# A change to a kernel

A Trainium2 kernel in raw Bass. Each change is traced through the code before it is run; then its result is given, and at the end why.

## The inputs

From the reference program:

~~~python
kernel_name = 'mk_decoder_postln_d4_seqx_r8_a9c818'
~~~

The reference program's inputs, by name, type and shape:

~~~text
x: float32 [16, 64, 128]
ctx_1024: float32 [16, 64, 128]
mask_BxSx1_ff1: float32 [16, 64, 1]
mask_BxS2_bk0: bool [16, 64]
mask_SxS2_bk1: bool [64, 64]
mask_Bx1xSxS2_ik1: int32 [16, 1, 64, 64]
L0_attn_Wq_w: float32 [128, 128]
L0_attn_Wq_b: float32 [128]
L0_attn_Wk_w: float32 [128, 128]
L0_attn_Wk_b: float32 [128]
L0_attn_Wv_w: float32 [128, 128]
L0_attn_Wv_b: float32 [128]
L0_attn_Wo_w: float32 [128, 128]
L0_attn_Wo_b: float32 [128]
L0_attn_Ww_w: float32 [16, 128]
L0_attn_Ww_b: float32 [16]
L0_attn_Wr_w: float32 [16, 128]
L0_attn_Wr_b: float32 [16]
L0_xattn_WQ: float32 [128, 128]
L0_xattn_bQ: float32 [128]
L0_xattn_WK: float32 [128, 128]
L0_xattn_bK: float32 [128]
L0_xattn_WV: float32 [128, 128]
L0_xattn_bV: float32 [128]
L0_xattn_WO: float32 [128, 128]
L0_xattn_bO: float32 [128]
L0_ffn_wqkv: float32 [2, 128, 1536]
L0_ffn_q_scale: float32 [2, 64]
L0_ffn_k_scale: float32 [2, 64]
L0_ffn_wo: float32 [2, 512, 128]
L0_ffn_ln_g: float32 [2, 128]
L0_ffn_ln_b: float32 [2, 128]
L0_ffn_w1: float32 [2, 128, 682]
L0_ffn_b1: float32 [2, 682]
L0_ffn_w2: float32 [2, 341, 128]
L0_ffn_b2: float32 [2, 128]
L1_attn_W_qkv: float32 [384, 128]
L1_xattn_Wq: float32 [128, 128]
L1_xattn_bq: float32 [128]
L1_xattn_Wk: float32 [128, 128]
L1_xattn_bk: float32 [128]
L1_xattn_Wv: float32 [128, 128]
L1_xattn_bv: float32 [128]
L1_xattn_Wo: float32 [128, 128]
L1_xattn_bo: float32 [128]
L1_ffn_scores: float32 [512, 8]
L1_ffn_expert_weights: float32 [512, 2]
L1_ffn_top_experts: int32 [512, 2]
L1_ffn_w1: float32 [128, 1024]
L1_ffn_w2: float32 [1024, 128]
L2_attn_W_in: float32 [128, 128]
L2_attn_b_in: float32 [128]
L2_attn_W_out: float32 [128, 128]
L2_attn_b_out: float32 [128]
L2_attn_decay: float32 []
L2_attn_mix: float32 []
L2_xattn_Wqkv: float32 [128, 384]
L2_xattn_bqkv: float32 [384]
L2_xattn_Wo: float32 [128, 128]
L2_xattn_bo: float32 [128]
L2_ffn_w_router: float32 [16, 128]
L2_ffn_gate_up_proj: float32 [16, 128, 512]
L2_ffn_down_proj: float32 [16, 256, 128]
L2_ffn_w_gate: float32 [256, 128]
L2_ffn_w_up: float32 [256, 128]
L2_ffn_w_down: float32 [128, 256]
L3_attn_W_q: float32 [128, 128]
L3_attn_W_k: float32 [128, 128]
L3_attn_W_v: float32 [128, 128]
L3_attn_W_o: float32 [128, 128]
L3_attn_b_o: float32 [128]
L3_attn_rel_emb: float32 [511, 8]
L3_xattn_Wq: float32 [128, 128]
L3_xattn_Wk: float32 [128, 128]
L3_xattn_Wv: float32 [128, 128]
L3_xattn_Wo: float32 [128, 128]
L3_ffn_Wg: float32 [8, 128]
L3_ffn_W1: float32 [8, 128, 512]
L3_ffn_b1: float32 [8, 512]
L3_ffn_W2: float32 [8, 512, 128]
L3_ffn_b2: float32 [8, 128]
~~~

## The kernel

This version passes the check below. Parts that the changes do not touch are left out, as marked.

~~~python
from contextlib import ExitStack
import numpy as np
import concourse.bass as bass
from concourse import mybir
ALU = mybir.AluOpType
ACT = mybir.ActivationFunctionType
F32 = mybir.dt.float32
I32 = mybir.dt.int32
U8 = mybir.dt.uint8
BF16 = mybir.dt.bfloat16
AX = mybir.AxisListType
P = 128
B, S = 16, 64
TOK = B * S
HALF = TOK // 2
NB = HALF // S
NT = HALF // P
HID = int(P * 4 * 2 / 3)
CH = [(0, 128), (128, 128), (256, HID - 256)]
EPS = 1e-5
BIG = 3e38
NE2, NF2 = 16, 256
NE3, NF3 = 8, 512
ATT = ["x0", "a1", "x1", "x2", "a3", "x3"]
FIRST = [("Aw", 416), ("Ab", 416), ("ident", 128), ("blocks", 128), ("seq_of", 8), ("neghalf", 1)]
REST = [("Ao", 128), ("Abo", 128), ("fold", 64), ("par16", 2), ("par32", 2), ("pair16", 8), ("pair32", 16),
# ... lines 27 to 34 left out
REST += [("ema.in", 128), ("ema.out", 128), ("ema.bin", 1), ("ema.bout", 128),
         ("decay", 1), ("mix", 1), ("e2.r", 16), ("e2.g", 256), ("e2.u", 256), ("e2.d", 256),
         ("e3.r", 8), ("e3.b1", 32), ("e3.b2", 128), ("rel", 64)]
EARLY = []
for _l in range(2):
    EARLY += [(f"f{_l}.wqkv", 1536), (f"f{_l}.wo", 512), (f"f{_l}.w1", 2 * HID), (f"f{_l}.w2", 384)]
EARLY += [("g.w1", 1024), ("g.w2", 1024)]
def columns(names):
    at, n = {}, 0
    for name, w in names:
        at[name] = (n, w)
        n += w
    return at, n
class Tally:
    def __init__(self):
        self.count = {}
    def __call__(self, sem, n=1):
        self.count[id(sem)] = self.count.get(id(sem), 0) + n
        return self.count[id(sem)]
    def now(self, sem):
        return self.count.get(id(sem), 0)
ATT_STEPS = {"project": 0, "scores": 1.01, "turn": 2.02, "values": 3.03, "fold": 4.04, "residual": 5.05, "finish": 6.06}
REL_STEPS = {"project": 0, "rel": 1.01, "scores": 3.02, "turn": 4.03, "values": 5.04, "fold": 6.05, "residual": 7.06, "finish": 8.07}
TAIL_STEPS = {"back": 0, "residual": 1, "finish": 2}
STRIDE = 1
GAP = 2
EMA_STEPS = {"mix": 0, "inner": 1.01, "back": 2.02, "residual": 3.03, "finish": 4.04}
SHIFT = {}
def chain_order(stages, engine):
    plan, start = [], 0
    for k, name in enumerate(stages):
        steps = (REL_STEPS if name == "a3" else ATT_STEPS if name in ATT else EMA_STEPS if name == "ema" else
                 TAIL_STEPS)
        subs = 2 if name == "x2" else 1
        for u in range(subs * NT):
            for step, after in steps.items():
                if step in ("fold", "residual", "finish") and u % subs != subs - 1:
                    continue
                plan.append((start + STRIDE * u + after + SHIFT.get((engine, step), 0), k, u, name, step))
        start += max(STRIDE * (subs - 1) + steps["finish"] + GAP, 0)
    for _, _, u, name, step in sorted(plan):
        subs = 2 if name == "x2" else 1
        yield name, step, u, u // subs, u % subs
def lagged(steps, n):
    for i in range(n + len(steps)):
        for lag, step in sorted(enumerate(steps), key=lambda s: s[1] != "rotate"):
            if 0 <= i - lag < n:
                yield step, i - lag
LOCAL = ["rotate", "turn_qk", "scores", "soft", "turn", "values", "out", "shift", "stats", "norm"]
MIX0 = ["project", "scale", "state", "mix"]
def decoder(nc, small, early, xperm, xtok, ctxT, mrow, mcol, mtok, pad_rows, att_rows, ik_rows, exw,
            gup, down, e3w1, e3w2, out):
# ... lines 87 to 89 left out
    scratch = nc.dram_tensor("rel_scratch", (NB, P * 512), F32, kind="Internal")
    with ExitStack() as ctx:
        def sb(name, shape, dt=F32):
            return ctx.enter_context(nc.sbuf_tensor(name, shape, dt))
        def sem(name):
            return ctx.enter_context(nc.semaphore(name))
        W = sb("W", [P, width])
        big = sb("big", [P, ewidth + NT * 1024])
        pairs = sb("pairs", [P, 8, HALF])
        X = sb("X", [P, NT, P])
        X1 = sb("X1", [P, NT, P])
        XB = sb("XB", [P, NT, P])
        XT = sb("XT", [P, HALF])
        HT = sb("HT", [P, NB, S])
        CT = sb("CT", [P, HALF])
        Q = sb("Q", [P, NB, 2, S])
        VX = sb("VX", [P, NT, 8, 34])
# ... lines 107 to 112 left out
        ON = sb("ON", [P, NT, 2, P])
# ... lines 114 to 132 left out
        YF = sb("YF", [P, HALF])
        G = sb("G", [P, 4, HALF])
# ... lines 135 to 146 left out
        QM = sb("QM", [P, 4, 2, 2, S])
        PM = sb("PM", [P, 4, 2, P])
        HS = sb("HS", [P, 2, 2, S])
        ss = sb("ss", [P, NT, 16])
        rn = sb("rn", [P, NT, 16])
        def w(name, a=0, b=None):
            o, n = at[name]
            return W[:, o + a:o + (n if b is None else b)]
        def early_w(name, a=0, b=None):
            o, n = eat[name]
            return big[:, o + a:o + (n if b is None else b)]
        M1, M2 = pairs[:, 0:4, :], pairs[:, 4:8, :]
        RAW = big[:, ewidth:ewidth + NT * 1024].rearrange("p (t i n) -> p t i n", t=NT, i=2)
        KT = [pT[:, 1, 0:4, :], pT[:, 1, 4:8, :]]
# ... lines 161 to 163 left out
        VS = G
        RB = [QM[:, 0:2].rearrange("p a b c q -> p (a b c q)"), QM[:, 2:4].rearrange("p a b c q -> p (a b c q)"),
              PM[:, 0:2].rearrange("p a b q -> p (a b q)"), PM[:, 2:4].rearrange("p a b q -> p (a b q)")]
        def room(a, n, pattern, **k):
            return big[:, a:a + n].rearrange(pattern, **k)
        XP = big[:, 0:HALF]
        Z = room(512, 832, "p (j n) -> p j n", j=2)
        SQ = room(1536, 512, "p (j n) -> p j n", j=2)
        RN = room(2048, 64, "p (j n) -> p j n", j=2)
        SS = room(2112, 64, "p (j n) -> p j n", j=2)
        SG = room(2176, 64, "p (j n) -> p j n", j=2)
        QK = room(2304, 512, "p (j n) -> p j n", j=2)
        VW = room(2816, 256, "p (j n) -> p j n", j=2)
        VJ = room(3072, 2048, "p (j s n) -> p j s n", j=2, s=8)
        AM = room(5120, 2048, "p (j s n) -> p j s n", j=2, s=8)
# ... lines 179 to 183 left out
        bank = [ctx.enter_context(nc.psum_tensor(f"bank{i}", [P, 512], F32)) for i in range(8)]
        S0, S1, T0, T1, F0, F1, OB, YB = bank
# ... lines 186 to 194 left out
        def tsem(name):
            q = sem(name)
            turn_sems.append(q)
            return q
# ... lines 199 to 237 left out
        BIASED = ("a0", "x0", "x1", "ema", "x2", "a3")
        LAST_NORM = 12 * NT
        def tile(ap, t):
            return ap[:, t * P:(t + 1) * P]
        def PR(t):
            return pr[:, t % 2, 0:4, :, :].rearrange("p h b k -> p (h b k)")
        def keys(u):
            return pairs[:, :, (u % 4) * P:(u % 4 + 1) * P]
        def bc(ap, shape, dim):
            return ap.unsqueeze(dim).to_broadcast(shape)
# ... lines 248 to 250 left out
            def next_turn(used=turn_sems):
                sp.wait_ge(turn_done, 4)
                for q in used:
                    sp.sem_clear(q)
                for q in (go_pe, go_act, go_dve, go_pool):
                    sp.sem_inc(q, 1)
# ... lines 257 to 310 left out
        def _(pe):
            due = Tally()
            hold = {}
            def fill(b, used_by):
                if b in hold:
                    pe.wait_ge(*hold[b])
                hold[b] = (used_by, due(used_by))
                return bank[b]
            def end_of_turn():
                pe.drain().then_inc(turn_done, 1)
                pe.wait_ge(go_pe, 1)
                pe.sem_clear(go_pe)
                hold.clear()
                due.count.clear()
# ... lines 325 to 327 left out
            with pe.Fori(0, 2):
                pe.wait_ge(xp_in, 16)
                for step, g in lagged(MIX0, 4):
                    j = g % 2
                    if step == "project":
                        ps = fill(j, z_ready)
                        mm(ps[:, 0:416], tile(XP, g), w("Aw"), start=True, stop=True).then_inc(proj_full, 1)
                    if step == "state":
                        pe.wait_ge(qk_ready, due(qk_ready))
                        pe.transpose(fill(2, qT_ready)[:, 0:P], QK[:, j, 0:P], ident).then_inc(qT_full, 1)
                        pe.wait_ge(vj_ready, due(vj_ready))
                        for h in range(2):
                            mm(fill(4 + h, am_ready)[:, :], QK[:, j, P:2 * P],
                               VJ[:, j, 4 * h:4 * h + 4, :].rearrange("p s n -> p (s n)"),
                               start=True, stop=True).then_inc(state_full, 1)
                    if step == "mix":
                        pe.wait_ge(am_ready, 2 * g + 2)
                        pe.wait_ge(qT_ready, g + 1)
                        ps = fill(6, ot_stored)
                        for c in range(8):
                            last = mm(ps[:, 16 * c:16 * c + 16], AM[:, j, c, :], QTp[:, j, 16 * c:16 * c + 16],
                                      start=True, stop=True)
                        last.then_inc(mix_full, 1)
                end_of_turn()
            def x_to_features(src, t):
                pe.transpose(fill(5, xt_ready)[:, 0:P], src[:, t, :], ident).then_inc(x_turned, 1)
            def chain(*stages):
                at_ = {}
                for name, step, u, t, s_ in chain_order(stages, "pe"):
                    a = att.get(name)
                    if a:
                        wide = a["heads"] == 16
                        V, blk = (VX, 34) if wide else (VX32, 18)
                        src = CT if a["ctx"] else XT
                    if step == "inner":
                        pe.wait_ge(inp_ready, due(inp_ready))
                        mm(fill(4, act_ready)[:, 0:P], w("ema.in"), tile(YF, t), start=True, stop=True).then_inc(up_full, 1)
                    if step == "back":
                        ps = fill(7, y_used)
                        if name == "a0":
                            mm(ps[:, 0:P], tile(OTh, t), w("Ao"), start=True, stop=True).then_inc(y_full, 1)
                        elif name == "ema":
                            pe.wait_ge(ema_ready, due(ema_ready))
                            mm(ps[:, 0:P], tile(G[:, 1, :], t), w("ema.out"), start=True, stop=True).then_inc(y_full, 1)
                        else:
                            pe.transpose(ps[:, 0:P], tile(YF, t), ident).then_inc(y_full, 1)
                    if step == "project":
                        if name == "x0" and t == 0:
                            pe.wait_ge(ctx_in, 16)
                        pe.wait_ge(xt_ready, at_["x", t])
                        mm(fill(5, k_split)[:, 0:P], w(f"{name}.k"), tile(src, t), start=True, stop=True).then_inc(k_full, 1)
                        at_["k", u] = due.now(k_split)
                        if s_ == 0:
                            ps = fill(4, qv_split)
                            mm(ps[:, 0:P], tile(src, t), w(f"{name}.v"), start=True, stop=True)
                            mm(ps[:, P:2 * P], w(f"{name}.q"), tile(XT, t), start=True, stop=True).then_inc(qv_full, 1)
                            at_["q", t] = due.now(qv_split)
                    if step == "rel":
                        pe.wait_ge(qv_split, at_["q", t])
                        for b in range(2):
                            mm(fill(6 + b, rel_ready)[:, :], Q[:, 2 * t + b, :, :].rearrange("p c q -> p (c q)"),
                               relp[:, :, :].rearrange("p h k -> p (h k)"), start=True, stop=True).then_inc(rel_full, 1)
                    if step == "scores":
                        pe.wait_ge(qv_split, at_["q", t])
                        pe.wait_ge(k_split, at_["k", u])
                        freed = {None: centered, "rel": rel_added}.get(a["mask"], capped)
                        for b in range(2):
                            mm(fill(b, freed)[:, :].rearrange("p (h k) -> p h k", h=8),
                               Q[:, 2 * t + b, :, :].rearrange("p c q -> p (c q)"),
                               keys(u)[:, :, b * S:(b + 1) * S], start=True, stop=True).then_inc(scored, 1)
                    if step == "turn":
                        pe.wait_ge(exped, due(exped, 2))
                        for h in range(2):
                            ps = fill(2 + h, pt_ready)
                            for p in range(4):
                                last = pe.transpose(tile(ps, p), pr[:, u % 2, 4 * h + p, :, :].rearrange(
                                    "p b k -> p (b k)"), ident)
                            last.then_inc(turned, 1)
                        at_["p", u] = due.now(pt_ready)
                    if step == "values":
                        pe.wait_ge(pt_ready, at_["p", u])
                        ps = fill(6, on_ready)
                        for p in range(8):
# ... lines 411 to 414 left out
                    if step == "fold":
                        pe.wait_ge(on_ready, at_["on", t])
                        ps = fill(4, o_ready)
                        for b in range(2):
# ... lines 419 to 421 left out
                    if step == "residual" and a:
                        pe.wait_ge(o_ready, at_["o", t])
                        mm(fill(7, y_used)[:, 0:P], oT[:, t % 2, :], w(f"{name}.o"), start=True, stop=True).then_inc(y_full, 1)
                    if step == "finish":
# ... lines 426 to 428 left out
            def first_ffn(l):
                pe.wait_ge(f0_in if l == 0 else f1_in, 16)
                o = {}
                for t in range(NT):
                    pe.wait_ge(xt_ready, due.now(xt_ready) - (NT - 1 - t))
                    h = HT[:, 2 * t:2 * t + 2, :].rearrange("p b k -> p (b k)")
                    for i in range(2):
# ... lines 436 to 440 left out
                for step, t in lagged(LOCAL, NT):
# ... lines 442 to 485 left out
                    if step == "shift":
                        pe.wait_ge(x1_ready, o["x", t])
                        pe.transpose(fill(3, hs_ready)[:, 0:P], X1[:, t, :], ident).then_inc(shifted, 1)
                        o["s", t] = due.now(hs_ready)
                    if step == "stats":
                        pe.wait_ge(hs_ready, o["s", t])
                        pe.transpose(fill(3, back_used)[:, 0:P], HS[:, t % 2, :, :].rearrange("p b k -> p (b k)"),
                                     ident).then_inc(restored, 1)
                    if step == "norm":
                        pe.wait_ge(hn_ready, due(hn_ready))
                        pe.transpose(fill(3, h2_ready)[:, 0:P], res[:, t % 2, :], ident).then_inc(normed, 1)
                pe.wait_ge(h2_ready, due.now(h2_ready))
                due(exped, NT)
                def up(c):
                    a, n = CH[c]
                    for i, b in enumerate((4, 5)):
                        ps = fill(b, h_ready if i == 0 else act_ready)
                        mm(ps[0:n, :], early_w(f"f{l}.w1", i * HID + a, i * HID + a + n), XT[:, :],
                           start=True, stop=True).then_inc(up_full, 1)
                def down_(c):
                    _, n = CH[c]
                    pe.wait_ge(h_ready, due.now(h_ready) - (min(c + 1, 2) - c))
                    ps = fill(6, yf_ready) if c == 0 else OB
                    last = mm(ps[:, :], early_w(f"f{l}.w2", c * P, (c + 1) * P)[0:n, :], sm[0:n, c, :],
                              start=(c == 0), stop=(c == 2))
                    if c == 2:
                        last.then_inc(down_full, 1)
# ... lines 513 to 517 left out
                down_(2)
                pe.wait_ge(yf_ready, due.now(yf_ready))
                if l == 1:
                    return
                for step, t in lagged(["back", "residual"], NT):
                    if step == "back":
                        pe.transpose(fill(7, x1_ready)[:, 0:P], tile(YF, t), ident).then_inc(y_full, 1)
                        o["x", t] = due.now(x1_ready)
                    if step == "residual":
                        pe.wait_ge(x1_ready, o["x", t])
                        x_to_features(XB, t)
            def gelu_ffn():
                pe.wait_ge(g_in, 16)
                pe.wait_ge(*hold[5])
                for c in range(9):
                    if c < 8:
                        mm(fill(4 + c % 2, act_ready)[:, :], early_w("g.w1", c * P, (c + 1) * P), XT[:, :],
                           start=True, stop=True).then_inc(up_full, 1)
                    if c >= 1:
                        pe.wait_ge(act_ready, due.now(act_ready) - (1 if c < 8 else 0))
                        ps = fill(6, yf_ready) if c == 1 else OB
                        last = mm(ps[:, :], early_w("g.w2", (c - 1) * P, c * P), G[:, (c - 1) % 4, :],
                                  start=(c == 1), stop=(c == 8))
                last.then_inc(down_full, 1)
                pe.wait_ge(yf_ready, due.now(yf_ready))
            def logits(name, n):
                pe.wait_ge(*hold[5])
                ps = fill(6, lg_ready)
                for t in range(NT):
                    last = mm(ps[:, t * n:(t + 1) * n], tile(XT, t), w(name), start=True, stop=True)
                last.then_inc(logit_full, 1)
            def top1_ffn():
                logits("e2.r", NE2)
                h_at, up_at = {}, {}
                def up(k):
                    if k == 0:
                        rhs = XT[:, :]
                    else:
                        pe.wait_ge(xe_ready, k)
                        rhs = G[:, k % 2, :]
                    for c in range(2):
                        for i, b in enumerate((4 + c, 2 + c)):
# ... lines 560 to 562 left out
                            mm(ps[:, :], lhs, rhs, start=True, stop=True).then_inc(up_full, 1)
                    h_at[k] = due.now(h_ready)
                def choose(k):
                    mm(fill(0, xe_ready)[:, :], pick[:, k - 1, :], oneT[:, :], start=True,
                       stop=True).then_inc(picked, 1)
                def down_(k):
                    pe.wait_ge(h_ready, h_at[k])
                    for c in range(2):
                        first, stop = (k == 0 and c == 0), (k == NE2 and c == 1)
                        ps = fill(6, yf_ready) if first else OB
                        lhs = w("e2.d", c * P, (c + 1) * P) if k == 0 else dn_w[:, k - 1, c, :]
                        last = mm(ps[:, :], lhs, sm[:, 2 * (k % 2) + c, :], start=first, stop=stop)
                    if k == NE2:
                        last.then_inc(down_full, 1)
                up(0)
                down_(0)
                pe.wait_ge(one_ready, due(one_ready))
                ps = fill(1, choice_ready)
                for t in range(NT):
                    last = pe.transpose(ps[0:NE2, t * P:(t + 1) * P], one[:, t, :], ident)
                last.then_inc(choice_full, 1)
                pe.wait_ge(xs_ready, due(xs_ready))
                for t in range(NT):
                    x_to_features(XB, t)
                pe.wait_ge(*hold[1])
                pe.wait_ge(e2_in, 16 * 12)
                choose(1)
                for k in range(1, NE2 + 1):
                    up(k)
                    if k < NE2:
                        choose(k + 1)
                    if k >= 2:
                        down_(k - 1)
                down_(NE2)
                pe.wait_ge(yf_ready, due.now(yf_ready))
            def top2_ffn():
                logits("e3.r", NE3)
                act_at = {}
                def up(e):
                    for c in range(4):
                        mm(fill(4 + c % 2, act_ready)[:, :], w1_w[:, e, c * P:(c + 1) * P], XT[:, :],
                           start=True, stop=True).then_inc(up_full, 1)
                    act_at[e] = due.now(act_ready)
                def down_(e):
                    pe.wait_ge(act_ready, act_at[e])
                    h = G if e % 2 == 0 else sm
                    ps = fill(2 + e % 2, o3_used)
                    for t in range(NT):
                        for c in range(4):
                            last = mm(tile(ps, t), tile(h[:, c, :], t), w2_w[:, e, c, :],
                                      start=(c == 0), stop=(c == 3))
                    last.then_inc(o3_full, 1)
# ... lines 615 to 620 left out
                last.then_inc(gate_full, 1)
                pe.wait_ge(*hold[0])
                ps = fill(1, acc_ready)
                for t in range(NT):
# ... lines 625 to 647 left out
        def _(act):
            due = Tally()
            def end_of_turn():
                act.drain().then_inc(turn_done, 1)
                act.wait_ge(go_act, 1)
                act.sem_clear(go_act)
                due.count.clear()
            def inverse_roots(dst, src):
                act.wait_ge(ss_ready, due(ss_ready))
                act.activation(src, src, ACT.Ln).then_inc(act_link, 1)
                act.wait_ge(act_link, due(act_link))
                act.activation(dst, src, ACT.Exp, scale=-0.5).then_inc(rn_ready, 1)
            act.wait_ge(first_in, 16)
            with act.Fori(0, 2) as it:
                for step, g in lagged(MIX0, 4):
                    j = g % 2
                    if step == "project":
                        act.wait_ge(z_ready, g + 1)
                        act.activation(SQ[:, j, :], Z[:, j, 0:256], ACT.Square).then_inc(sq_ready, 1)
                        act.activation(SG[:, j, :], Z[:, j, 384:416], ACT.Exp, scale=-1.0).then_inc(sig_ready, 1)
                        inverse_roots(RN[:, j, :], SS[:, j, :])
                    if step == "state":
                        act.wait_ge(qT_full, g + 1)
                        act.copy(QTp[:, j, :], T0[:, 0:P]).then_inc(qT_ready, 1)
                    if step == "mix":
                        act.wait_ge(mix_full, g + 1)
                        act.copy(OTall[:, :, bass.ds(it * 32 + g * 8, 8)],
                                 OB[:, 0:P].rearrange("p (j i) -> p i j", i=16)).then_inc(ot_stored, 1)
                end_of_turn()
            def stream_out(t, shifted_too):
                act.wait_ge(x_turned, due(x_turned))
                if shifted_too:
                    src = F1[:, 0:P].rearrange("p (b k) -> p b k", b=2)
                    act.copy(HT[0:S, 2 * t:2 * t + 2, :], src[0:S])
                    act.copy(HT[S:P, 2 * t:2 * t + 2, 1:S], src[S:P, :, 0:S - 1]).then_inc(xt_ready, 1)
                else:
                    act.copy(tile(XT, t), F1[:, 0:P]).then_inc(xt_ready, 1)
            def chain(*stages):
                for name, step, u, t, s_ in chain_order(stages, "act"):
                    a = att.get(name)
                    if step == "inner":
                        act.wait_ge(up_full, due(up_full))
                        act.activation(tile(G[:, 0, :], t), F0[:, 0:P], ACT.Relu, bias=w("ema.bin")).then_inc(act_ready, 1)
                    if step == "project":
                        act.wait_ge(k_full, due(k_full))
                        pair = w("pair16") if a["heads"] == 16 else w("pair32")
                        for p in range(8):
                            g = 8 * s_ + p
                            last = act.activation(keys(u)[:, p, :], F1[:, 0:P], ACT.Identity,
                                                  bias=bkm[:, a["i"], g:g + 1], scale=pair[:, g:g + 1])
                        last.then_inc(k_split, 1)
                    if step == "rel":
                        for b in (2 * t, 2 * t + 1):
                            act.wait_ge(rel_full, b + 1)
                            if b >= 4:
                                act.wait_ge(rel_stored[b % 2], 16 * ((b - 4) // 2 + 1))
                            act.copy(G[:, b % 4, :], bank[6 + b % 2][:, :]).then_inc(rel_ready, 1)
                    if step == "scores":
                        ready = centered if a["mask"] is None else pcentered
                        due(scored, 2)
                        for b in range(2):
                            act.wait_ge(ready, due(ready))
                            act.activation(pr[:, u % 2, :, b, :],
                                           sm[:, 2 * (u % 2) + b, :].rearrange("p (h k) -> p h k", h=8),
                                           ACT.Exp, scale=a["scale"]).then_inc(exped, 1)
                    if step == "turn":
                        for h in range(2):
                            act.wait_ge(turned, due(turned))
                            act.copy(pT[:, u % 2, 4 * h:4 * h + 4, :],
                                     bank[2 + h][:, :].rearrange("p (h n) -> p h n", h=4)).then_inc(pt_ready, 1)
                    if step == "fold":
                        act.wait_ge(folded, due(folded))
                        act.copy(oT[:, t % 2, :], F0[:, 0:P]).then_inc(o_ready, 1)
                    if step == "finish":
                        stream_out(t, name == "x0")
            def output(bias=None):
                act.wait_ge(down_full, due(down_full))
                if bias is None:
                    act.copy(YF[:, :], OB[:, :]).then_inc(yf_ready, 1)
                else:
                    act.activation(YF[:, :], OB[:, :], ACT.Identity, bias=bias).then_inc(yf_ready, 1)
            def first_ffn(l):
                for t in range(NT):
                    for i in range(2):
# ... lines 732 to 735 left out
                        act.activation(sm[:, u % 4, :], bank[4 * (1 - t % 2) + i][:, :], ACT.Square).then_inc(squared, 1)
                        act.copy(RAW[:, t, i, :], bank[4 * (1 - t % 2) + i][:, :]).then_inc(raw_ready, 1)
                    act.wait_ge(v2_full, due(v2_full))
                    act.copy(VS[:, t, :], bank[6 + t % 2][:, :]).then_inc(v2_ready, 1)
                inverse_roots(rn[:, :, :], ss[:, :, :])
                if l == 0:
                    act.wait_ge(zeroed, 2)
                for step, t in lagged(LOCAL, NT):
                    if step == "turn_qk":
# ... lines 745 to 752 left out
                        act.wait_ge(rot_full, due(rot_full))
                        act.copy(KT[t % 2], T1[:, :].rearrange("p (a n) -> p a n", a=4)).then_inc(kt_ready, 1)
                    if step == "scores":
                        if t >= 2:
                            act.wait_ge(turned, due.now(turned) + 1)
                        act.wait_ge(pcentered, due(pcentered))
                        act.activation(PR(t), sm[:, t % 2, :], ACT.Exp,
# ... lines 760 to 777 left out
                    if step == "shift":
                        act.wait_ge(shifted, due(shifted))
                        src = T1[:, 0:P].rearrange("p (b k) -> p b k", b=2)
                        act.copy(HS[0:S, t % 2, :, :], src[0:S])
                        act.copy(HS[S:P, t % 2, :, 1:S], src[S:P, :, 0:S - 1]).then_inc(hs_ready, 1)
                    if step == "norm":
                        act.wait_ge(normed, due(normed))
# ... lines 785 to 796 left out
            def gelu_ffn():
                for c in range(8):
                    act.wait_ge(up_full, due(up_full))
                    act.activation(G[:, c % 4, :], bank[4 + c % 2][:, :], ACT.Gelu_apprx_tanh).then_inc(act_ready, 1)
                output()
            def top1_ffn():
                def gates(k):
                    for c in range(2):
                        act.wait_ge(up_full, due(up_full))
                        act.activation(sm[:, 2 * (k % 2) + c, :], bank[4 + c][:, :], ACT.Silu).then_inc(act_ready, 1)
                        due(up_full)
                act.wait_ge(lg_ready, due(lg_ready))
                act.activation(sig[:, :, :], lg[:, :, :], ACT.Sigmoid).then_inc(sig_ready, 1)
                gates(0)
                act.wait_ge(choice_full, due(choice_full))
                act.copy(oneT[:, :], S1[0:NE2, :]).then_inc(choice_ready, 1)
                for t in range(NT):
                    act.wait_ge(x_turned, due(x_turned))
                    act.copy(HT[:, 2 * t:2 * t + 2, :].rearrange("p b k -> p (b k)"), F1[:, 0:P]).then_inc(xt_ready, 1)
                for k in range(1, NE2 + 1):
                    gates(k)
                output()
            def top2_ffn():
                due(lg_ready)
                def gelus(e):
                    h = G if e % 2 == 0 else sm
                    for c in range(4):
                        act.wait_ge(up_full, due(up_full))
                        act.activation(h[:, c, :], bank[4 + c % 2][:, :], ACT.Gelu,
                                       bias=w("e3.b1", 4 * e + c, 4 * e + c + 1)).then_inc(act_ready, 1)
                act.wait_ge(gap_ready, due(gap_ready))
                act.activation(col[:, 4, :], col[:, 3, :], ACT.Exp).then_inc(sig_ready, 1)
                gelus(0)
                act.wait_ge(gate_full, due(gate_full))
                act.copy(gT[:, :], S0[0:NE3, :]).then_inc(gt_ready, 1)
                for e in range(1, NE3):
                    gelus(e)
            act.copy(pick[:, :, :], bc(w("ident")[0:NE2, 0:NE2], [NE2, NE2, P], 2)).then_inc(init_act, 1)
            act.wait_ge(rest_in, 16)
            act.wait_ge(init_pool, 1)
# ... lines 837 to 849 left out
        def _(dve):
            due = Tally()
            def link(ins):
                ins.then_inc(dve_link, 1)
                dve.wait_ge(dve_link, due(dve_link))
            def end_of_turn():
                dve.drain().then_inc(turn_done, 1)
                dve.wait_ge(go_dve, 1)
                dve.sem_clear(go_dve)
                due.count.clear()
            tt, ts, stt = dve.tensor_tensor, dve.tensor_scalar, dve.scalar_tensor_tensor
            dve.wait_ge(first_in, 16)
            with dve.Fori(0, 2):
                for step, g in lagged(MIX0, 4):
                    j = g % 2
                    if step == "project":
# ... lines 866 to 871 left out
                        link(dve.tensor_reduce(SS[:, j, :], SQ[:, j, :].rearrange("p (h d) -> p h d", d=8), AX.X,
                                               ALU.add))
                        ts(SS[:, j, :], SS[:, j, :], 1e-24, None, ALU.max).then_inc(ss_ready, 1)
                    if step == "scale":
                        dve.wait_ge(rn_ready, g + 1)
# ... lines 877 to 906 left out
            ts(w("not_first"), w("not_first"), w("decay"), None, ALU.mult)
            ts(omix[:, :], w("mix"), -1.0, 1.0, ALU.mult, ALU.add).then_inc(init_dve, 1)
            dve.wait_ge(init_dve, 1)
            def stats(src, t):
                link(dve.bn_stats(st[:, t % 2, :], src))
                dve.bn_aggr(mv[:, t % 2, :], st[:, t % 2, :]).then_inc(var_ready, 1)
            def finish(src, t):
                dve.wait_ge(rstd_ready, due(rstd_ready))
                ts(X[:, t, :], src, mv[:, t % 2, 0:1], rstd[:, t % 2, :], ALU.subtract, ALU.mult).then_inc(x_ready, 1)
                due(x_ready)
            def own_norms_done():
                if due.now(x_ready):
                    dve.wait_ge(x_ready, due.now(x_ready))
            def mask_x0():
                dve.wait_ge(masks_in, 16 * 6)
                c0 = cap[:, 0, :, :]
                link(tt(c0, m_row[:, :, :], bc(m_col[:, :], [P, NB, S], 2), ALU.mult))
                link(ts(c0, c0, 0.0, BIG, ALU.is_gt, ALU.mult))
                link(ts(c0, c0, -BIG, 10.0, ALU.add, ALU.mult))
                link(ts(c0, c0, BIG, None, ALU.add))
            def masks_x2_x3():
                c1, c2 = cap[:, 1, :, :], cap[:, 2, :, :]
                link(tt(c1, m_pad[:, :, :], bc(m_att[:, :], [P, NB, S], 1), ALU.max))
                f = sm[:, 0, :].rearrange("p (b k) -> p b k", b=NB)
                link(ts(f, c1, 0.0, BIG, ALU.is_equal, ALU.mult))
                link(stt(c1, c1, -1e9 / att["x2"]["scale"], f, ALU.mult, ALU.add))
                link(ts(f, m_ik[:, :, :], 0.0, -1e9 / att["x3"]["scale"], ALU.is_equal, ALU.mult))
                link(ts(c2, m_ik[:, :, :], 0.0, BIG, ALU.not_equal, ALU.mult))
                link(tt(c2, c2, f, ALU.add))
            def chain(*stages):
# ... lines 937 to 939 left out
                for name, step, u, t, s_ in chain_order(stages, "dve"):
# ... lines 941 to 947 left out
                    if step == "mix":
                        dve.wait_ge(xt_ready, XT_BEFORE_EMA - NT + t + 1)
                        x, y = tile(XT, t), tile(YF, t)
                        link(ts(y, x, w("mix"), None, ALU.mult))
                        x, y = (v.rearrange("p (b k) -> p b k", b=2) for v in (x, y))
                        stt(y[:, :, 1:S], x[:, :, 0:S - 1], omix[:, :], y[:, :, 1:S], ALU.mult, ALU.add).then_inc(inp_ready, 1)
                    if step == "inner":
                        dve.wait_ge(act_ready, due(act_ready))
                        dve.tensor_tensor_scan(tile(G[:, 1, :], t), tile(w("not_first"), t), tile(G[:, 0, :], t), 0.0,
                                               ALU.mult, ALU.add).then_inc(ema_ready, 1)
                    if step in ("project", "back") and name in BIASED and s_ == 0:
                        xb_at[name, t] = due(xb_ready)
                    if step == "project" and s_ == 0:
                        dve.wait_ge(qv_full, due(qv_full))
                        for b in range(2):
                            r = slice(b * S, (b + 1) * S)
                            tt(V[r, t, :, b * n:(b + 1) * n], F0[r, 0:P].rearrange("p (h d) -> p h d", d=n),
                               w(f"{name}.bv")[r].rearrange("p (h d) -> p h d", d=n), ALU.add)
                        for c in range(2):
                            last = ts(Q[:, 2 * t:2 * t + 2, c, :], F0[:, P:2 * P].rearrange("p (b q) -> p b q", b=2),
                                      w(f"{name}.bq"), par[:, c:c + 1], ALU.add, ALU.mult)
                        last.then_inc(qv_split, 1)
                    if step == "scores":
                        if name == "x0" and u == 0:
                            mask_x0()
                        if u % 2 in used:
                            dve.wait_ge(exped, used[u % 2])
                        for b in range(2):
                            slot = 2 * (u % 2) + b
                            dve.wait_ge(scored, due(scored))
                            sc = bank[b][:, :].rearrange("p (h k) -> p h k", h=8)
                            dst = sm[:, slot, :].rearrange("p (h k) -> p h k", h=8)
                            top = mx[:, slot, :]
                            if a["mask"] is None:
                                link(dve.tensor_reduce(top, sc, AX.X, ALU.max))
                                tt(dst, sc, bc(top, [P, 8, S], 2), ALU.subtract).then_inc(centered, 1)
                                continue
                            if a["mask"] == "rel":
                                dve.wait_ge(rel_back[(2 * t + b) % 4], 32 * ((2 * t + b) // 4 + 1))
                                tt(sm[:, slot, :], bank[b][:, :], RB[(2 * t + b) % 4], ALU.add).then_inc(rel_added, 1)
# ... lines 988 to 1009 left out
                    if step == "residual":
# ... lines 1011 to 1015 left out
                        if name == "x0":
                            stt(out_, YB[:, 0:P], m_tok[:, t:t + 1], XB[:, t, :], ALU.mult, ALU.add).then_inc(y_used, 1)
                        elif name == "gelu":
                            stt(out_, YB[:, 0:P], ew[:, t:t + 1], X[:, t, :], ALU.mult, ALU.add).then_inc(y_used, 1)
# ... lines 1020 to 1028 left out
            def first_ffn(l):
                cur = X if l == 0 else XB
                def swapped(t, i):
                    dve.wait_ge(raw_ready, 2 * (NT * l + t) + i + 1)
                    z = RAW[:, t, i, :].rearrange("p (h c d) -> p h c d", h=8, c=2)
                    m = M2[:, (2 * t + i) % 4, :].rearrange("p (h c d) -> p h c d", h=8, c=2)
                    table = rot[:, l, 2 * i + 1, :].rearrange("p (c d) -> p c d", c=2)
                    for c in range(2):
                        last = tt(m[:, :, c, :], z[:, :, 1 - c, :], bc(table[:, c, :], [P, 8, 32], 1), ALU.mult)
                    last.then_inc(m2_ready, 1)
                def rotate(t, i):
                    dve.wait_ge(m1_ready, due(m1_ready))
                    dve.wait_ge(m2_ready, due(m2_ready))
                    tt(RAW[:, t, i, :], M1[:, (2 * t + i) % 4, :], M2[:, (2 * t + i) % 4, :],
                       ALU.add).then_inc(rotated, 1)
# ... lines 1044 to 1054 left out
                dve.wait_ge(summed, due(summed, 2 * NT))
                ts(ss[:, :, :], ss[:, :, :], 1e-24, None, ALU.max).then_inc(ss_ready, 1)
                for step, t in lagged(LOCAL, NT):
                    if step == "rotate":
# ... lines 1059 to 1098 left out
                if l == 0:
                    for t in range(NT):
                        dve.wait_ge(y_full, due(y_full))
                        tt(XB[:, t, :], YB[:, 0:P], X1[:, t, :], ALU.add).then_inc(x1_ready, 1)
            def gelu_ffn():
                masks_x2_x3()
                due(act_ready, 8)
                dve.wait_ge(ew_ready, due(ew_ready))
            def choose_first(dst, src, n, table):
                link(dve.tensor_reduce(col[:, 0, :], src, AX.X, ALU.max))
                link(tt(tmp[:, :, 0:n], src, bc(col[:, 0, :], [P, NT, n], 2), ALU.is_equal))
                link(tt(tmp[:, :, 0:n], tmp[:, :, 0:n], bc(table, [P, NT, n], 1), ALU.mult))
                link(dve.tensor_reduce(col[:, 1, :], tmp[:, :, 0:n], AX.X, ALU.max))
                return tt(dst, tmp[:, :, 0:n], bc(col[:, 1, :], [P, NT, n], 2), ALU.is_equal)
            def top1_ffn():
                dve.wait_ge(logit_full, due(logit_full))
                dve.tensor_copy(lg[:, :, :], OB[:, 0:NT * NE2].rearrange("p (t e) -> p t e", t=NT)).then_inc(lg_ready, 1)
                dve.wait_ge(lg_ready, due(lg_ready))
                choose_first(one[:, :, :], lg[:, :, :], NE2, w("down16")).then_inc(one_ready, 1)
# ... lines 1118 to 1124 left out
                def hidden(k):
                    for c in range(2):
                        dve.wait_ge(act_ready, due(act_ready))
                        dve.wait_ge(up_full, UP_BEFORE_TOP1 + 4 * k + 2 * c + 2)
                        tt(sm[:, 2 * (k % 2) + c, :], bank[2 + c][:, :], sm[:, 2 * (k % 2) + c, :],
                           ALU.mult).then_inc(h_ready, 1)
                def tokens(k):
                    dve.wait_ge(picked, due(picked))
                    tt(G[:, k % 2, :], HT[:, :, :].rearrange("p b k -> p (b k)"), S0[:, :], ALU.mult).then_inc(xe_ready, 1)
                hidden(0)
                dve.wait_ge(xt_ready, XT_BEFORE_EMA + 3 * NT)
                tokens(1)
                for k in range(1, NE2 + 1):
# ... lines 1138 to 1140 left out
            def top2_ffn():
                dve.wait_ge(logit_full, due(logit_full))
                l8, g8 = lg[:, :, 0:NE3], gate[:, :, 0:NE3]
                dve.tensor_copy(l8, OB[:, 0:NT * NE3].rearrange("p (t e) -> p t e", t=NT)).then_inc(lg_ready, 1)
                dve.wait_ge(lg_ready, due(lg_ready))
                link(choose_first(one[:, :, 0:NE3], l8, NE3, w("down8")))
# ... lines 1147 to 1158 left out
                dve.wait_ge(b2_full, 1)
                tt(XB[:, :, :], S1[:, :].rearrange("p (t n) -> p t n", t=NT), X[:, :, :], ALU.add).then_inc(acc_ready, 1)
                dve.wait_ge(acc_ready, 1)
                for e in range(NE3):
# ... lines 1163 to 1176 left out
            XT_BEFORE_EMA = 7 * NT
# ... lines 1178 to 1191 left out
        def _(pool):
            due = Tally()
            def link(ins):
                ins.then_inc(pool_link, 1)
                pool.wait_ge(pool_link, due(pool_link))
            def end_of_turn():
                pool.drain().then_inc(turn_done, 1)
                pool.wait_ge(go_pool, 1)
                pool.sem_clear(go_pool)
                due.count.clear()
# ... lines 1202 to 1226 left out
            def norms(n=NT):
                for t in range(n):
                    rstds(t)
            def rstds(t):
                pool.wait_ge(var_ready, due(var_ready))
                link(ts(veps[:, t % 2, :], mv[:, t % 2, 1:2], EPS, None, ALU.add))
                tt(rstd[:, t % 2, :], veps[:, t % 2, :], half, ALU.pow).then_inc(rstd_ready, 1)
            def chain(*stages):
                at_ = {}
                if due.now(x_ready):
                    pool.wait_ge(x_ready, due.now(x_ready))
                if stages[-1] in ATT:
                    pool.memset(ON[:, :, :, :], 0.0).then_inc(on_clear, 1)
                for name, step, u, t, s_ in chain_order(stages, "pool"):
                    if step in ("project", "back") and name in BIASED and s_ == 0:
                        if t in at_:
                            pool.wait_ge(x_ready, at_[t])
                        if name == "x0":
                            link(ts(XB[:, t, :], w("x0.bo"), m_tok[:, t:t + 1], None, ALU.mult))
                            tt(XB[:, t, :], X[:, t, :], XB[:, t, :], ALU.add).then_inc(xb_ready, 1)
                        else:
                            b = w("Abo") if name == "a0" else w("ema.bout") if name == "ema" else w(f"{name}.bo")
                            tt(XB[:, t, :], X[:, t, :], b, ALU.add).then_inc(xb_ready, 1)
                    if step == "scores" and att[name]["mask"] is not None:
                        for b in range(2):
                            slot = 2 * (u % 2) + b
                            pool.wait_ge(mx_ready, due(mx_ready))
                            v = sm[:, slot, :].rearrange("p (h k) -> p h k", h=8)
                            tt(v, v, bc(mx[:, slot, :], [P, 8, S], 2), ALU.subtract).then_inc(pcentered, 1)
                    if step == "residual":
                        rstds(t)
                    if step == "finish":
                        at_[t] = due(x_ready)
# ... lines 1260 to 1335 left out
def pack(names, parts):
    out = np.zeros((P, sum(n for _, n in names)), np.float32)
    a = 0
    for name, n in names:
        v = parts[name]
        out[:v.shape[0], a:a + n] = v
        a += n
    return out
def rows(v):
    return np.broadcast_to(v.reshape(1, -1), (P, v.size))
def chunks(v):
    return v.reshape(-1, P, v.shape[-1]).transpose(1, 0, 2).reshape(P, -1)
def kernel(**inputs):
# ... lines 1349 to 1367 left out
    for a, (q, k, v, o, bq, bk, bv, bo) in weights.items():
# ... lines 1369 to 1371 left out
    fill = np.zeros(3 * P - HID, np.float32)
# ... lines 1373 to 1383 left out
    parts.update({
# ... lines 1385 to 1390 left out
        "rel": np.tile(i["L3_attn_rel_emb"][0:S].T, (16, 1)),
# ... lines 1392 to 1413 left out
    for n, a in arrays.items():
        arrays[n] = a = np.ascontiguousarray(a)
        args.append(nc.dram_tensor(n, a.shape, mybir.dt.from_np(a.dtype), kind="ExternalInput").ap())
    y = nc.dram_tensor("y", (B, S, P), F32, kind="ExternalOutput").ap()
# ... lines 1418 to 1421 left out
~~~

## The check

Each version is built for the chip and then run in the instruction-level simulator with its race detector on. The run must end, and the outputs must be finite and agree with the reference within bounds. A version can fail by a data race, a semaphore race, a deadlock, NaN or inf, wrong values, a read of memory that it has not written, or a refusal by the build. The simulator fills memory that was never written with NaN and refuses most reads of bytes that still belong to an earlier tile.

## Change 1, to the kernel above

~~~diff
--- before.py
+++ after.py
@@ -53,13 +53,14 @@
         return self.count[id(sem)]
     def now(self, sem):
         return self.count.get(id(sem), 0)
-ATT_STEPS = {"project": 0, "scores": 1.01, "turn": 2.02, "values": 3.03, "fold": 4.04, "residual": 5.05, "finish": 6.06}
-REL_STEPS = {"project": 0, "rel": 1.01, "scores": 3.02, "turn": 4.03, "values": 5.04, "fold": 6.05, "residual": 7.06, "finish": 8.07}
-TAIL_STEPS = {"back": 0, "residual": 1, "finish": 2}
-STRIDE = 1
-GAP = 2
+ATT_STEPS = {'kv': -0.01, 'project': 0, 'scores': 1.91, 'turn': 2.92, 'values': 3.93, 'fold': 5.24, 'residual': 6.25, 'finish': 7.26}
+REL_STEPS = {'kv': -0.01, 'project': 0, 'rel': 1.01, 'scores': 3.92, 'turn': 4.93, 'values': 5.94, 'fold': 7.25, 'residual': 8.26, 'finish': 9.27}
+TAIL_STEPS = {'back': 0, 'residual': 1.0, 'finish': 2.0}
+CONTEXT_EARLY = (3, 1)
+STRIDE = 1.0
+GAP = 1.4
 EMA_STEPS = {"mix": 0, "inner": 1.01, "back": 2.02, "residual": 3.03, "finish": 4.04}
-SHIFT = {}
+SHIFT = {('dve', 'finish'): -0.5}
 def chain_order(stages, engine):
     plan, start = [], 0
     for k, name in enumerate(stages):
@@ -68,6 +69,8 @@
         subs = 2 if name == "x2" else 1
         for u in range(subs * NT):
             for step, after in steps.items():
+                if step == "kv" and name[0] == "x":
+                    after -= CONTEXT_EARLY[subs - 1]
                 if step in ("fold", "residual", "finish") and u % subs != subs - 1:
                     continue
                 plan.append((start + STRIDE * u + after + SHIFT.get((engine, step), 0), k, u, name, step))
@@ -350,7 +353,7 @@
                         last.then_inc(mix_full, 1)
                 end_of_turn()
             def x_to_features(src, t):
-                pe.transpose(fill(5, xt_ready)[:, 0:P], src[:, t, :], ident).then_inc(x_turned, 1)
+                pe.transpose(fill(6, xt_ready)[:, 0:P], src[:, t, :], ident).then_inc(x_turned, 1)
             def chain(*stages):
                 at_ = {}
                 for name, step, u, t, s_ in chain_order(stages, "pe"):
@@ -371,17 +374,21 @@
                             mm(ps[:, 0:P], tile(G[:, 1, :], t), w("ema.out"), start=True, stop=True).then_inc(y_full, 1)
                         else:
                             pe.transpose(ps[:, 0:P], tile(YF, t), ident).then_inc(y_full, 1)
-                    if step == "project":
-                        if name == "x0" and t == 0:
+                    if step == "kv":
+                        if a["ctx"]:
                             pe.wait_ge(ctx_in, 16)
-                        pe.wait_ge(xt_ready, at_["x", t])
+                        else:
+                            pe.wait_ge(xt_ready, at_["x", t])
                         mm(fill(5, k_split)[:, 0:P], w(f"{name}.k"), tile(src, t), start=True, stop=True).then_inc(k_full, 1)
                         at_["k", u] = due.now(k_split)
                         if s_ == 0:
-                            ps = fill(4, qv_split)
-                            mm(ps[:, 0:P], tile(src, t), w(f"{name}.v"), start=True, stop=True)
-                            mm(ps[:, P:2 * P], w(f"{name}.q"), tile(XT, t), start=True, stop=True).then_inc(qv_full, 1)
-                            at_["q", t] = due.now(qv_split)
+                            mm(fill(4, qv_split)[:, 0:P], tile(src, t), w(f"{name}.v"), start=True,
+                               stop=True).then_inc(qv_full, 1)
+                    if step == "project" and s_ == 0:
+                        pe.wait_ge(xt_ready, at_["x", t])
+                        mm(fill(4, qv_split)[:, 0:P], w(f"{name}.q"), tile(XT, t), start=True,
+                           stop=True).then_inc(qv_full, 1)
+                        at_["q", t] = due.now(qv_split)
                     if step == "rel":
                         pe.wait_ge(qv_split, at_["q", t])
                         for b in range(2):
@@ -528,7 +535,7 @@
                         x_to_features(XB, t)
             def gelu_ffn():
                 pe.wait_ge(g_in, 16)
-                pe.wait_ge(*hold[5])
+                pe.wait_ge(xt_ready, due.now(xt_ready))
                 for c in range(9):
                     if c < 8:
                         mm(fill(4 + c % 2, act_ready)[:, :], early_w("g.w1", c * P, (c + 1) * P), XT[:, :],
@@ -541,7 +548,7 @@
                 last.then_inc(down_full, 1)
                 pe.wait_ge(yf_ready, due.now(yf_ready))
             def logits(name, n):
-                pe.wait_ge(*hold[5])
+                pe.wait_ge(xt_ready, due.now(xt_ready))
                 ps = fill(6, lg_ready)
                 for t in range(NT):
                     last = mm(ps[:, t * n:(t + 1) * n], tile(XT, t), w(name), start=True, stop=True)
@@ -677,18 +684,18 @@
             def stream_out(t, shifted_too):
                 act.wait_ge(x_turned, due(x_turned))
                 if shifted_too:
-                    src = F1[:, 0:P].rearrange("p (b k) -> p b k", b=2)
+                    src = OB[:, 0:P].rearrange("p (b k) -> p b k", b=2)
                     act.copy(HT[0:S, 2 * t:2 * t + 2, :], src[0:S])
                     act.copy(HT[S:P, 2 * t:2 * t + 2, 1:S], src[S:P, :, 0:S - 1]).then_inc(xt_ready, 1)
                 else:
-                    act.copy(tile(XT, t), F1[:, 0:P]).then_inc(xt_ready, 1)
+                    act.copy(tile(XT, t), OB[:, 0:P]).then_inc(xt_ready, 1)
             def chain(*stages):
                 for name, step, u, t, s_ in chain_order(stages, "act"):
                     a = att.get(name)
                     if step == "inner":
                         act.wait_ge(up_full, due(up_full))
                         act.activation(tile(G[:, 0, :], t), F0[:, 0:P], ACT.Relu, bias=w("ema.bin")).then_inc(act_ready, 1)
-                    if step == "project":
+                    if step == "kv":
                         act.wait_ge(k_full, due(k_full))
                         pair = w("pair16") if a["heads"] == 16 else w("pair32")
                         for p in range(8):
@@ -812,7 +819,7 @@
                 act.copy(oneT[:, :], S1[0:NE2, :]).then_inc(choice_ready, 1)
                 for t in range(NT):
                     act.wait_ge(x_turned, due(x_turned))
-                    act.copy(HT[:, 2 * t:2 * t + 2, :].rearrange("p b k -> p (b k)"), F1[:, 0:P]).then_inc(xt_ready, 1)
+                    act.copy(HT[:, 2 * t:2 * t + 2, :].rearrange("p b k -> p (b k)"), OB[:, 0:P]).then_inc(xt_ready, 1)
                 for k in range(1, NE2 + 1):
                     gates(k)
                 output()
@@ -957,14 +964,17 @@
                                                ALU.mult, ALU.add).then_inc(ema_ready, 1)
                     if step in ("project", "back") and name in BIASED and s_ == 0:
                         xb_at[name, t] = due(xb_ready)
-                    if step == "project" and s_ == 0:
+                    if step == "kv" and s_ == 0:
                         dve.wait_ge(qv_full, due(qv_full))
                         for b in range(2):
                             r = slice(b * S, (b + 1) * S)
-                            tt(V[r, t, :, b * n:(b + 1) * n], F0[r, 0:P].rearrange("p (h d) -> p h d", d=n),
-                               w(f"{name}.bv")[r].rearrange("p (h d) -> p h d", d=n), ALU.add)
+                            last = tt(V[r, t, :, b * n:(b + 1) * n], F0[r, 0:P].rearrange("p (h d) -> p h d", d=n),
+                                      w(f"{name}.bv")[r].rearrange("p (h d) -> p h d", d=n), ALU.add)
+                        last.then_inc(qv_split, 1)
+                    if step == "project" and s_ == 0:
+                        dve.wait_ge(qv_full, due(qv_full))
                         for c in range(2):
-                            last = ts(Q[:, 2 * t:2 * t + 2, c, :], F0[:, P:2 * P].rearrange("p (b q) -> p b q", b=2),
+                            last = ts(Q[:, 2 * t:2 * t + 2, c, :], F0[:, 0:P].rearrange("p (b q) -> p b q", b=2),
                                       w(f"{name}.bq"), par[:, c:c + 1], ALU.add, ALU.mult)
                         last.then_inc(qv_split, 1)
                     if step == "scores":
~~~

### Trace

1. Hunks in diff order.
 - Step tables: new `kv` entry, shifted `scores`..`finish`, `GAP` 1.4, `CONTEXT_EARLY = (3, 1)`, and `finish` on DVE 0.5 earlier.
 - `chain_order`: `kv` of cross stages moves forward by 3 (x2: by 1).
 - `x_to_features`: PSUM bank 5 becomes bank 6, still released by `xt_ready`.
 - PE `project`: split into `kv` (bank 5 keys, bank 4 values) and `project` (bank 4 query), with two `qv_full` and two `qv_split` per token tile.
 - `gelu_ffn`, `logits`: `pe.wait_ge(*hold[5])` becomes a wait on `xt_ready`.
 - ACT `stream_out` and the HT copy of `top1_ffn`: `F1` becomes `OB`.
 - ACT key split moves to step `kv`.
 - DVE: the V write moves to `kv`, and Q reads `F0[:, 0:P]`.

2. Are the names consistent? `S0, S1, T0, T1, F0, F1, OB, YB = bank` makes F1 bank 5 and OB bank 6. The transposes now target bank 6 and the copies read OB, so producer and consumer agree. ACT and DVE may read PSUM, and the copies write SBUF. The operands are legal.

3. Do the `qv` counts match between PE and DVE? For each t, PE issues one values matmul (`fill(4, qv_split)`, `qv_full`) and one query matmul with the same pair. DVE has one `due(qv_full)` wait and one `qv_split` increment in each step. The sort keys of `kv` and `project` carry no SHIFT, so both engines compute the same floats and the same order. `at_["q", t]` is taken after the query's fill, so it covers the earlier V write of that t, and `scores` waits on it. The counts hold.

4. Can an early `kv` overwrite keys or V still in use? Take a1 followed by x1, if chained. The start of x1 is 7.26 + 1.4 = 8.66, so its `kv` sits at 5.65, 6.65, 7.65, 8.65 for t = 0..3. The a1 `scores` steps sit at 1.91, 2.91, 3.91, 4.91 and the `values` steps at 3.93, 4.93, 5.93, 6.93. For each t the reader comes first in PE order. DVE writes V only after `qv_full`, and ACT writes keys only after `k_full`. The Trainium skill's TensorE page says matmuls start and complete in program order, so those increments follow the earlier reads.
 For a3 then x3 the start is 9.27 + 1.4 = 10.67. x3 `kv` is at 7.66..10.66, against a3 `values` at 5.94..8.94. Same result.

5. x2 has u = 0..7 and `keys(u)` uses slot u % 4. `kv` for u = 4 is at start + 2.99, while `scores` for u = 0 is at start + 1.91. For u = 7 it is 5.99 against 4.91 for u = 3. Slots are read before reuse. V is VX32 when the heads are not 16, written once per t at s_ = 0.

6. Does the DVE `finish` shift create a cycle? DVE `finish` sits at t + 6.76 and waits on `rstd_ready` from Pool's `residual` at t + 6.25, which waits on `var_ready` of DVE's `residual`, also at 6.25. PE `finish` at 7.26 comes later. For the tail the positions are 1.0, 1.5, 2.0. `mv[:, t % 2]` is reused by t + 2 at 8.25, after 6.76. No cycle arises here.

7. The early x0 `kv` uses CT, and `pe.wait_ge(ctx_in, 16)` precedes each use. Later self-attention `kv` waits `at_["x", t]`, set in the preceding stage's finish (those lines are left out); each `kv` sits `GAP` - 0.01 = 1.39 after that finish, so program order allows it.

8. Bank 6 now has a new user, so every bank 6 holder matters. The rule is `if b in hold: pe.wait_ge(*hold[b])`, followed by a new hold. Holders are `values` (`on_ready`), `rel` (`rel_ready`), `logits` (`lg_ready`), the FFN accumulators (`yf_ready`) and now `x_to_features`.
 - In chains, `on_ready` comes from work not depending on a later PE finish as far as printed; the remaining lines of `values` are left out.
 - In `first_ffn(0)`, `pe.wait_ge(yf_ready, due.now(yf_ready))` stands before the `x_to_features(XB, t)` calls. The accumulator is already evacuated.
 - In `gelu_ffn`, the `xt_ready` wait covers all XT tiles, and `fill(6, yf_ready)` then finds its hold met.

9. What does bank 6 hold inside `top1_ffn`? Follow PE.
 - `logits("e2.r", NE2)`: `fill(6, lg_ready)`. DVE copies OB and releases it.
 - `up(0)`: banks 4, 2, 5, 3.
 - `down_(0)`: for k = 0, c = 0, `first` is true, so `ps = fill(6, yf_ready)`. Say yf_ready's total was N; `hold[6] = (yf_ready, N + 1)`. c = 1 writes OB. `stop` is only at k == NE2 and c == 1, so the accumulation group remains open.
 - `fill(1, choice_ready)` concerns bank 1 only.
 - `for t in range(NT): x_to_features(XB, t)`: at t = 0 this is now `fill(6, xt_ready)`, which emits `pe.wait_ge(yf_ready, N + 1)`.

10. Who supplies the increment N + 1? In ACT's `top1_ffn` it is `output()`, after `gates(k)` for k = 1..16. `output` begins with `act.wait_ge(down_full, due(down_full))`. PE increments `down_full` only in `if k == NE2: last.then_inc(down_full, 1)`, inside `down_(NE2)`, which PE issues after the blocked transposes. ACT moreover waits first on `x_turned`, which the blocked transpose would supply. So PE waits for ACT and ACT for PE.

11. Could an earlier increment meet N + 1? Each printed `fill(6, yf_ready)` (first FFN, gelu, top1) pairs with one `output` increment, and PE waits the exact totals at `yf_ready` after each block. A surplus would unbalance those waits. Parts of `top1_ffn` are left out (lines 560 to 562 and DVE lines), but 560 to 562 sit in `up`'s loop over banks 4 + c and 2 + c, not bank 6. Before the change the transposes used bank 5, whose holder `h_ready` or `act_ready` is met after `gates(0)`, so the cycle is new.

12. Even without that wait, the transpose would overwrite columns 0:P of the open k = 0 sum in OB. That fault lies behind the blocked wait and is not reached.

13. Weighing: the schedule hunks close in steps 3 to 7, with no earlier race in printed lines. The bank 6 move makes `top1_ffn` wait on its own final evacuation. This holds on every schedule and stops PE at its first XB transpose there, with ACT stuck on `x_turned`. The forecast is a hang.

Verdict before the run: it deadlocks (chance of passing: 3 in 100).

### Result

The version deadlocked.

~~~text
DeadlockException: Deadlock detected!
simulate(): machine quiescent with 37 timeline(s) still parked — deadlock:
  core 0 I-159: parked on SemWait { wait: SyncWait { sync_type: semaphore, id: 149, ant_name: Some("down_full"), wait_mode: sem_ge_imm, wait_value: Some(4), wait_reg: None }, receive_overhead_ns: 0 }
  core 0 I-1995: parked on SemWait { wait: SyncWait { sync_type: semaphore, id: 177, ant_name: Some("yf_ready"), wait_mode: sem_ge_imm, wait_value: Some(4), wait_reg: None }, receive_overhead_ns: 29 }
  core 0 I-3717: parked on SemWait { wait: SyncWait { sync_type: semaphore, id: 142, ant_name: Some("x_turned"), wait_mode: sem_ge_imm, wait_value: Some(37), wait_reg: None }, receive_overhead_ns: 8 }
[cut]
~~~

## Trying a fix

Steps 9 and 10 of the trace found this fault. The printed part of the message fits: 37 for `x_turned` is the first `top1_ffn` transpose, after nine groups of four; 4 for `yf_ready` and `down_full` is the fourth FFN's output. The rest is cut. Only these transposes need bank 5 back.

~~~diff
--- before.py
+++ after.py
@@ -353,6 +353,6 @@
                         last.then_inc(mix_full, 1)
                 end_of_turn()
-            def x_to_features(src, t):
-                pe.transpose(fill(6, xt_ready)[:, 0:P], src[:, t, :], ident).then_inc(x_turned, 1)
+            def x_to_features(src, t, b=6):
+                pe.transpose(fill(b, xt_ready)[:, 0:P], src[:, t, :], ident).then_inc(x_turned, 1)
             def chain(*stages):
                 at_ = {}
@@ -591,5 +591,5 @@
                 pe.wait_ge(xs_ready, due(xs_ready))
                 for t in range(NT):
-                    x_to_features(XB, t)
+                    x_to_features(XB, t, 5)
                 pe.wait_ge(*hold[1])
                 pe.wait_ge(e2_in, 16 * 12)
@@ -820,5 +820,5 @@
                 for t in range(NT):
                     act.wait_ge(x_turned, due(x_turned))
-                    act.copy(HT[:, 2 * t:2 * t + 2, :].rearrange("p b k -> p (b k)"), OB[:, 0:P]).then_inc(xt_ready, 1)
+                    act.copy(HT[:, 2 * t:2 * t + 2, :].rearrange("p b k -> p (b k)"), F1[:, 0:P]).then_inc(xt_ready, 1)
                 for k in range(1, NE2 + 1):
                     gates(k)
~~~

Inside `top1_ffn` the transposes and the ACT copies use bank 5 again, whose holder is released after `gates(0)`, and the open sum in `OB` stays whole. No count changes: `up(1)` waits for `xt_ready` through `hold[5]`. All other transposes keep bank 6. The remaining risk is the part behind the hang, a3 with its bank 6 `rel` matmuls and the early `kv` of x3; its printed order looks sound, but the DMA lines are left out. Chance of passing: 77 in 100.

The patched version passed the check.

The run confirms the cure of the deadlock in the simulator; the patched version was not run on a chip. It gives up only the bank 6 move inside `top1_ffn`. The bank 5 claims for `gates(0)` and `up(1)` guess at the left-out fill in `up`. "All other transposes keep bank 6" holds for `x_to_features` calls only: `pe.transpose(fill(3, hs_ready)` uses bank 3. The schedule hunks were not tested alone.

## Why change 1 failed

The rule is the code's own: `fill` waits for the last holder before a bank is used again. Here that holder is an accumulation that stays open across the call. Its release is ACT's `yf_ready`, which needs `down_full`, and PE, the waiting engine, gives that only later in its own program. Before the change the transposes used bank 5, whose holder there belongs to the finished k = 0 work. A chip would hang too; the Trainium skill's page on debugging hangs lists unsatisfiable semaphore waits as a cause.

The trace in hindsight. The forecast was right. Steps 9 and 10 decided it: `hold[6]` still names `yf_ready` when the XB transposes begin.

Step 8's "Holders are" list is incomplete: the mix loop also has `fill(6, ot_stored)`, and `hold.clear()` in `end_of_turn` removes that one. It also omits a bank 6 use in `first_ffn`, where ACT copies `bank[6 + t % 2]` out and raises `v2_ready`. Step 11's "`h_ready` or `act_ready` is met after `gates(0)`" rests on the left-out fill in `up`; if it is `h_ready`, DVE's `hidden(0)` is needed too.

The result settles step 11's doubt about a surplus: the awaited increment never came. Step 12's overwrite of the open sum was not run; the patched version does not have it, as its transposes in `top1_ffn` use bank 5.

To carry over. When a shared helper moves to another PSUM bank, check at every call site whether that bank holds an open accumulation, and whether the release its `fill` would wait for can come only after the call.
